# Turning the normalised tiles with DMA transposes from the ACT queue in place of PE transposes, with two alternating PSUM banks for the key product

A Trainium2 kernel in raw Bass, reviewed for correctness before it was run.

## The reference

~~~python
import numpy as np
import jax
import jax.numpy as jnp
def _softmax(x, axis=-1):
    return jax.nn.softmax(x, axis=axis)
def _gelu(x):
    return jax.nn.gelu(x, approximate=True)
def _silu(x):
    return jax.nn.silu(x)
def _sigmoid(x):
    return jax.nn.sigmoid(x)
def _layernorm(x, axis=-1, eps=1e-05):
    m = jnp.mean(x, axis=axis, keepdims=True)
    v = jnp.var(x, axis=axis, keepdims=True)
    return (x - m) / jnp.sqrt(v + eps)
def _scatter_add(tgt, idx, src, axis=0):
    return tgt.at[idx].add(src)
def _segment_sum(src, seg, n):
    return jax.ops.segment_sum(src, seg, n)
kernel_name = 'mk_gps_d1_gnn_r8_599abf'
def setup_inputs(seed: int=0):
    np.random.seed(seed)
    _w = jnp.asarray
    def _rec_inputs():
        import jax
        import jax.numpy as jnp
        _gk = jax.random.key(seed)
        x = -0.0002117 + 1 * jax.random.normal(jax.random.fold_in(_gk, 1), (6250, 512), jnp.float32)
        src = jax.random.randint(jax.random.fold_in(_gk, 2), (100000,), 0, 6250, jnp.int32)
        dst = jax.random.randint(jax.random.fold_in(_gk, 3), (100000,), 0, 6250, jnp.int32)
        _o = jnp.argsort(dst, stable=True)
        src = src[_o]
        dst = dst[_o]
        return (x, src, dst)
    x, src, dst = _rec_inputs()
    def _L0_gnn_setup():
        import jax, jax.numpy as jnp
        import numpy as np
        N = 6250
        E = 100000
        F_IN = 512
        F_OUT = 512
        key = jax.random.key(seed)
        k_feat, k_src, k_dst, k_w1, k_b1, k_w2, k_b2 = jax.random.split(key, 7)
        feat = jax.random.normal(k_feat, (N, F_IN), dtype=jnp.float32)
        src_idx = jax.random.randint(k_src, (E,), 0, N, dtype=jnp.int32)
        dst_idx = jax.random.randint(k_dst, (E,), 0, N, dtype=jnp.int32)
        deg = jax.ops.segment_sum(jnp.ones((E,), jnp.float32), dst_idx, num_segments=N)
        in_deg = jnp.maximum(deg, 1.0)
        stdv = 1.0 / np.sqrt(F_IN)
        W1 = jax.random.uniform(k_w1, (F_OUT, F_IN), jnp.float32, -stdv, stdv)
        b1 = jax.random.uniform(k_b1, (F_OUT,), jnp.float32, -stdv, stdv)
        W2 = jax.random.uniform(k_w2, (F_OUT, F_IN), jnp.float32, -stdv, stdv)
        b2 = jax.random.uniform(k_b2, (F_OUT,), jnp.float32, -stdv, stdv)
        return {'feat': feat, 'src_idx': src_idx, 'dst_idx': dst_idx, 'in_deg': in_deg, 'W1': W1, 'b1': b1, 'W2': W2, 'b2': b2}
    _L0_gnn_all = _L0_gnn_setup()
    _L0_gnn_in = {k: v for k, v in _L0_gnn_all.items() if k in ('W1', 'b1', 'W2', 'b2')}
    del _L0_gnn_all
    def _L0_mix_setup():
        import jax, jax.numpy as jnp
        import numpy as np
        NUM_HEADS = 16
        EPS = 1e-15
        key = jax.random.key(seed)
        k1, k2, k3, k4 = jax.random.split(key, 4)
        B, N, C = (4, 2048, 512)
        x = jax.random.normal(k1, (B, N, C), dtype=jnp.float32)
        qkv_weight = jax.random.normal(k2, (3 * C, C), dtype=jnp.float32) * 0.02
        proj_weight = jax.random.normal(k3, (C, C), dtype=jnp.float32) * 0.02
        proj_bias = jax.random.normal(k4, (C,), dtype=jnp.float32) * 0.02
        return {'x': x, 'qkv_weight': qkv_weight, 'proj_weight': proj_weight, 'proj_bias': proj_bias}
    _L0_mix_all = _L0_mix_setup()
    _L0_mix_in = {k: v for k, v in _L0_mix_all.items() if k in ('qkv_weight', 'proj_weight', 'proj_bias')}
    del _L0_mix_all
    def _L0_ffn_setup():
        import jax, jax.numpy as jnp
        import numpy as np
        B, S, D = (32, 512, 512)
        E, H, O, K = (8, 256, 512, 2)
        key = jax.random.key(seed)
        ks = jax.random.split(key, 5)
        sc = lambda k, shape, scale: jax.random.normal(k, shape, jnp.float32) * scale
        return {'x': sc(ks[0], (B, S, D), 1.0), 'attn_w': sc(ks[1], (D, 1), 0.05), 'attn_b': jnp.zeros((1,), jnp.float32), 'gate_w': sc(ks[2], (D, E), 0.05), 'gate_b': jnp.zeros((E,), jnp.float32), 'w1': sc(ks[3], (E, D, H), 0.02), 'b1': jnp.zeros((E, H), jnp.float32), 'w2': sc(ks[4], (E, H, O), 0.02), 'b2': jnp.zeros((E, O), jnp.float32)}
    _L0_ffn_all = _L0_ffn_setup()
    _L0_ffn_in = {k: v for k, v in _L0_ffn_all.items() if k in ('attn_w', 'attn_b', 'gate_w', 'gate_b', 'w1', 'b1', 'w2', 'b2')}
    del _L0_ffn_all
    return {'x': x, 'src': src, 'dst': dst, 'L0_gnn_W1': _L0_gnn_in['W1'], 'L0_gnn_b1': _L0_gnn_in['b1'], 'L0_gnn_W2': _L0_gnn_in['W2'], 'L0_gnn_b2': _L0_gnn_in['b2'], 'L0_mix_qkv_weight': _L0_mix_in['qkv_weight'], 'L0_mix_proj_weight': _L0_mix_in['proj_weight'], 'L0_mix_proj_bias': _L0_mix_in['proj_bias'], 'L0_ffn_attn_w': _L0_ffn_in['attn_w'], 'L0_ffn_attn_b': _L0_ffn_in['attn_b'], 'L0_ffn_gate_w': _L0_ffn_in['gate_w'], 'L0_ffn_gate_b': _L0_ffn_in['gate_b'], 'L0_ffn_w1': _L0_ffn_in['w1'], 'L0_ffn_b1': _L0_ffn_in['b1'], 'L0_ffn_w2': _L0_ffn_in['w2'], 'L0_ffn_b2': _L0_ffn_in['b2']}
def reference(x, src, dst, L0_gnn_W1, L0_gnn_b1, L0_gnn_W2, L0_gnn_b2, L0_mix_qkv_weight, L0_mix_proj_weight, L0_mix_proj_bias, L0_ffn_attn_w, L0_ffn_attn_b, L0_ffn_gate_w, L0_ffn_gate_b, L0_ffn_w1, L0_ffn_b1, L0_ffn_w2, L0_ffn_b2):
    import jax
    import jax.numpy as jnp
    def _L0_gnn_ref(feat, src_idx, dst_idx, in_deg, W1, b1, W2, b2):
        import jax, jax.numpy as jnp
        import numpy as np
        N = 6250
        E = 100000
        F_IN = 512
        F_OUT = 512
        num_dst = in_deg.shape[0]
        agg = jax.ops.segment_sum(feat[src_idx], dst_idx, num_segments=num_dst)
        ah = agg / in_deg[:, None]
        out = jnp.einsum('nf,of->no', feat[:num_dst], W1) + b1 + jnp.einsum('nf,of->no', ah, W2) + b2
        return out
    def _L0_mix_ref(x, qkv_weight, proj_weight, proj_bias):
        import jax, jax.numpy as jnp
        import numpy as np
        NUM_HEADS = 16
        EPS = 1e-15
        B, N, C = x.shape
        H = NUM_HEADS
        D = C // H
        qkv = (x @ qkv_weight.T).reshape(B, N, 3, C)
        q = jax.nn.relu(qkv[:, :, 0]).reshape(B, N, H, D)
        k = jax.nn.relu(qkv[:, :, 1]).reshape(B, N, H, D)
        v = qkv[:, :, 2].reshape(B, N, H, D)
        qf = q.astype(jnp.float32)
        kf = k.astype(jnp.float32)
        vf = v.astype(jnp.float32)
        v_pad = jnp.concatenate([vf, jnp.ones_like(vf[..., :1])], axis=-1)
        vk = jnp.einsum('bnhc,bnhd->bhcd', v_pad, kf)
        vk_q = jnp.einsum('bnhd,bhcd->bnhc', qf, vk)
        proj_input = (vk_q[..., :-1] / (vk_q[..., -1:] + EPS)).astype(x.dtype).reshape(B, N, C)
        return proj_input @ proj_weight.T + proj_bias
    def _L0_ffn_ref(x, attn_w, attn_b, gate_w, gate_b, w1, b1, w2, b2):
        import jax, jax.numpy as jnp
        import numpy as np
        B, S, D = (32, 512, 512)
        E, H, O, K = (8, 256, 512, 2)
        scores = x @ attn_w + attn_b
        aw = jax.nn.softmax(scores, axis=1)
        pooled = jnp.sum(x * aw, axis=1)
        gates = jax.nn.softmax(pooled @ gate_w + gate_b, axis=-1)
        _, idx = jax.lax.top_k(gates, K)
        mask = jnp.sum(jax.nn.one_hot(idx, E, dtype=gates.dtype), axis=-2)
        g = gates * mask
        g = g / (jnp.sum(g, axis=-1, keepdims=True) + 1e-09)
        h = jax.nn.gelu(jnp.einsum('bsd,edh->ebsh', x, w1) + b1[:, None, None, :], approximate=False)
        eo = jax.nn.gelu(jnp.einsum('ebsh,eho->ebso', h, w2) + b2[:, None, None, :], approximate=False)
        return jnp.einsum('ebso,be->bso', eo, g)
    deg = jnp.maximum(jax.ops.segment_sum(jnp.ones(dst.shape, jnp.float32), dst, num_segments=6250), 1.0)
    xn = _layernorm(x, axis=-1)
    x = x + _L0_gnn_ref(xn, src, dst, deg, L0_gnn_W1, L0_gnn_b1, L0_gnn_W2, L0_gnn_b2) + _L0_mix_ref(xn[None], L0_mix_qkv_weight, L0_mix_proj_weight, L0_mix_proj_bias)[0]
    x = x + _L0_ffn_ref(_layernorm(x, axis=-1)[None], L0_ffn_attn_w, L0_ffn_attn_b, L0_ffn_gate_w, L0_ffn_gate_b, L0_ffn_w1, L0_ffn_b1, L0_ffn_w2, L0_ffn_b2)[0]
    return x
_drawn_inputs = setup_inputs
def setup_inputs(seed=0):
    import zlib
    import numpy as np
    out = dict(_drawn_inputs(seed))
    spreads = {'L0_ffn_gate_b': (0.0, 2.0), 'L0_ffn_b1': (0.0, 0.8), 'L0_ffn_b2': (0.0, 0.1)}
    factors = {'L0_mix_qkv_weight': 8.0,
     'L0_mix_proj_weight': 8.0,
     'L0_mix_proj_bias': 3.514,
     'L0_gnn_b1': 2.777,
     'L0_gnn_b2': 2.707}
    for name, (base, spread) in spreads.items():
        noise = np.random.default_rng([zlib.crc32(name.encode()), seed]).standard_normal(out[name].shape)
        drawn = base * np.exp(spread * noise) if base else spread * noise
        out[name] = jnp.asarray(drawn.astype(out[name].dtype))
    for name, factor in factors.items():
        out[name] = (out[name] * factor).astype(out[name].dtype)
    return out
~~~

## The kernel before

This version passed the check below.

Parts that the change does not touch are left out, as marked.

~~~python
from contextlib import ExitStack
import numpy as np
import concourse.bass as bass
from concourse import mybir
F32, F16, I32, U32, I16 = mybir.dt.float32, mybir.dt.float16, mybir.dt.int32, mybir.dt.uint32, mybir.dt.int16
ALU = mybir.AluOpType
ACT = mybir.ActivationFunctionType
AX = mybir.AxisListType
P = 128
N, D, E = 6250, 512, 100000
HEAD = 32
NE, H = 8, 256
C = D // P
HC = H // P
T = (N + P - 1) // P
TAIL = N - (T - 1) * P
ROWS = T * P
BLOCKS = (E + P - 1) // P
R = 16
U = 4
NULL = U // 2
COLS = (NULL + BLOCKS + (E % P == 0) + R - 1) // R * R
ROUNDS = COLS // R
RG = R // U
OG = 6
GROUPS = COLS // U
CH = (BLOCKS + P - 1) // P
FULL = BLOCKS // P
XI = 6
NS = 3
SKEW = 0
OFF = 3
LEAD = 6
G4 = 4
NG = T // G4
EPS_LN = 1e-5
EPS_ATT = 1e-15
EPS_GATE = 1e-9
SX = 2.0 ** 10
SW = 2.0 ** 14
SK = 2.0 ** -19
SP_ = 2.0 ** 14
LOW = -1e30
FAR = 32767
# ... lines 45 to 50 left out
RAW = (9, 15, 21, 27, 33, 45)
WK, WV, PJ, WQ, G1, G2 = range(6)
EDGES = 37
KP = 28
SLOTS = 4
LAYERS = ((1, T, 0), (T, T + 3, None))
STEPS = {i: [(WV, i + 1)] for i in range(-1, 3)}
# ... lines 58 to 63 left out
ORDER = [s for i in sorted(STEPS) for s in STEPS[i]]
STEPS_ALL = len(ORDER)
# ... lines 66 to 68 left out
def raw_read(t):
    s = t + OFF
    if t >= T - NS:
        return 0
# ... lines 73 to 87 left out
def program(nc, x, src, dst, gw1, gb1, gw2, gb2, qkv_w, proj_w, proj_b, attn_w, attn_b, gate_w, gate_b,
            w1, b1, w2, b2, out):
    ctx = ExitStack()
    with ctx:
        def sb(name, shape, dt):
            return ctx.enter_context(nc.sbuf_tensor(name, shape, dt))
        table = nc.dram_tensor("table", (N, 2 * D), F16, kind="Internal").ap()
        x2_dram = nc.dram_tensor("x2_rows", (ROWS, D), F32, kind="Internal").ap()
        pt_dram = nc.dram_tensor("proj_turned", (P, C * D), F32, kind="Internal").ap()
        xT = sb("xT", [P, T, 2 * C, P], F16)
        flat = xT[:, :, :, :].rearrange("p t a n -> p (t a n)").bitcast(F32)
        def slots(first, n):
            return flat[:, first * D:(first + n) * D]
# ... lines 101 to 105 left out
        raw_dst, raw_src = raw_dst.bitcast(I32), raw_src.bitcast(I32)
        below = edges[:, 4 * CH * P:].bitcast(F16)[:, 0:CH * (T + 1)].rearrange("p (a f) -> p a f", a=CH)
        wts = sb("wts", [P, 4, 2, C, D], F16)
        wk, wq, wg1, wg2 = (wts[:, k] for k in range(4))
        wm = wk
# ... lines 111 to 114 left out
        w2s = wts[:, 3].rearrange("p a c f -> p a (c f)").rearrange("p a (e c o) -> p a e c o", e=2, c=HC)
        ring = sb("ring", [P, R, 2 * D], F16)
        ring32 = ring[:, :, :].rearrange("p a f -> p (a f)").bitcast(F32).rearrange("p (a f) -> p a f", f=D)
        xin = ring32[:, 0:XI, :]
# ... lines 119 to 125 left out
        hT = ring[:, 2 * G4:4 * G4, :].rearrange("p a f -> p (a f)").rearrange(
            "p (b a e c n) -> p b a e c n", b=2, a=2, e=2, c=HC)
        onehot = sb("onehot", [P, OG * U, P], F16)
        oh32 = onehot[:, :, :].rearrange("p a f -> p (a f)").bitcast(F32)
        plb = oh32[:, 0:C * P].rearrange("p (a f) -> p a f", a=C)
# ... lines 131 to 133 left out
        diag_m, diag_end = work[:, 1, 0:P], work[:, 11, 0:2 * P]
        k32, khl, kacc = work[:, 4], [work[:, 5 + b].bitcast(F16) for b in range(2)], work[:, 7]
        x2, xn2, acc, pT_, x_in, w32, xb, ahT_ = (work[:, k] for k in range(8))
        ah = work[:, 8:12]
        ahT, pT = (v.bitcast(F16).rearrange("p (a c n) -> p a c n", a=2, c=C) for v in (ahT_, pT_))
        pre = work[:, 0:4].rearrange("p (b e) f -> p b e f", b=2)
        act2 = work[:, 4:8].rearrange("p (b e) f -> p b e f", b=2)
# ... lines 141 to 147 left out
        ident = sb("ident", [P, P], F32)
        ident16 = sb("ident16", [P, P], F16)
        ones = sb("ones", [P, P], F32)
        hmask = sb("hmask", [P, P], F16)
        iota_t = sb("iota_t", [P, P], F32)
        zero16 = sb("zero16", [P, P], F16)
        ones16 = sb("ones16", [P, P], F16)
        iota16 = sb("iota16", [P, P], F16)
        tile_base = sb("tile_base", [P, T + 1], F32)
        first_i = sb("first_i", [P, T + 2], I32)
        first_block = sb("first_block", [P, T + 1], I32)
        least = sb("least", [P, 4], F32)
        back16 = sb("back16", [P, 1], F16)
        unsorted = sb("unsorted", [P, 1], F32)
        row0 = sb("row0", [P, 1], F32)
# ... lines 163 to 180 left out
        rstd = rstd2[:, 0]
        nmr = sb("nmr", [P, 2, 1], F32)
        kinv = sb("kinv", [P, C], F32)
        kscale = sb("kscale", [P, C], F32)
        den = sb("den", [P, D // HEAD], F32)
        den2 = sb("den2", [P, D // HEAD], F32)
        dg = sb("dg", [P, 1], F32)
        rd = sb("rd", [P, 1], F32)
        sraw = sb("sraw", [P, 1], F32)
        sm = sb("sm", [P, 2], F32)
        negm = sb("negm", [P, 1], F32)
        e2 = sb("e2", [P, 2], F32)
        lsum = sb("lsum", [P, 1], F32)
        wp = sb("wp", [P, 1], F32)
        lw = sb("lw", [P, 1], F32)
        gst = sb("gst", [P, 8], F32)
        abb = sb("abb", [P, 1], F32)
        gwt = sb("gwt", [P, C, NE], F32)
        gbb = sb("gbb", [P, NE], F32)
        pld = sb("pld", [P, 8], F32)
        lg = sb("lg", [P, NE], F32)
        gts = sb("gts", [P, NE], F32)
        top = sb("top", [P, 8], F32)
        topi = sb("topi", [P, 8], U32)
        gexp = sb("gexp", [P, 2], F32)
        b1t = sb("b1t", [P, 2, HC], F32)
        bank = [ctx.enter_context(nc.psum_tensor(f"bank{k}", [P, D], F32)) for k in range(8)]
        ps_t = bank[4][:, :].bitcast(F16).rearrange("p (q n) -> p q n", q=2 * C)
        ps_k = ps_q = bank[5]
        ps_agg, ps_deg = bank[6], bank[7]
        ps_o, ps_b, ps_ta, ps_tp, ps_tx = bank[1], bank[2], bank[3], bank[4], bank[0]
        m_bank = [bank[k] for k in (4, 1, 0, 2)]
        names = """consts ident_made dve_chain pool_chain
            edges_loaded biases_loaded biases_added small_loaded awb_loaded floats_made below_made firsts_made
            wk_turned wk_hi wk_lo diag_made spread scales_made steps_turned steps_act steps_dve pt_stored pt_loaded
            mv_made std_made nmr_made xn_made hi_made lo_made
            t_made t_taken k_made k32_made khi_made klo_made kacc_made g_made
            ksum_made ksb_made gt_hi_copied gt_lo_copied vt_made vtm_made m_made mhi_made matrix_split
            arrived released iota_made oh_made oh_used q_made w_made den_made den2_made rec_made p_made turned_ah turned_p
            turned_x2 agg_made dg_made rd_made ah_made ahT_hi ahT_lo pT_hi pT_lo lin_made xa_made x2_made x2_stored
            st2_made mv2_made std2_made rs2_made xn2_made sraw_made sc_made negm_made exp_made
            m_kept l_made accs_made acc_made x2T_hi x2T_lo xb_made x_loaded2
            best_made wp_made lw_made pooled_made plb_made logits_made lg_made gexp_made chosen
            w1_hi w1_lo w2_hi w2_lo b1_loaded b2_loaded
            z_made g32_made h_hi h_lo eo_made pre_made act_made y_made y_half x2g_loaded out_stored turn pool_turn""".split()
        s = {n: ctx.enter_context(nc.semaphore(n)) for n in names}
        wk_loaded = [ctx.enter_context(nc.semaphore(f"wk_loaded{k}")) for k in range(2)]
        w_loaded = [None] + [ctx.enter_context(nc.semaphore(f"w_loaded{k}")) for k in range(1, 6)]
        e_loaded = [ctx.enter_context(nc.semaphore(f"e_loaded{k}")) for k in range(4)]
        x_loaded = [ctx.enter_context(nc.semaphore(f"xin_loaded{k}")) for k in range(XI)]
        row_stored = [ctx.enter_context(nc.semaphore(f"row_stored{k}")) for k in range(NS)]
        slot_loaded = [ctx.enter_context(nc.semaphore(f"slot_loaded{k}")) for k in range(R)]
        block = ctx.enter_context(nc.Block())
        NCONST = 13
        def natural(t):
            if t < T - NS:
                return xT[:, t + OFF].rearrange("p a n -> p (a n)")
            return (work[:, 10], work[:, 11], awb[:, :])[t - (T - NS)].bitcast(F16)
        def stored(eng, t):
            if t >= 0:
                eng.wait_ge(row_stored[t % NS], 16 * (t // NS) + 16)
        def one(a, k):
            return a[:, bass.ds(k, 1), :].rearrange("p a f -> p (a f)")
        def tile(t):
            return xT[:, bass.ds(t, 1), :, :].rearrange("p t a n -> p (t a) n")
        def half_expert(eng, v, e, h):
            rows = w1[bass.ds(v, 1), h * D // 2:(h + 1) * D // 2, :]
# ... lines 248 to 252 left out
        def _(sp):
# ... lines 254 to 284 left out
            for t in range(XI, T + XI):
                if t < T:
                    n = TAIL if t == T - 1 else P
                    sp.wait_ge(s["xn_made"], t - XI + 1)
                    sp.wait_ge(s["hi_made"], t - XI + 1)
                    sp.dma_start(xin[0:n, t % XI, :], x[t * P:t * P + n, :]).then_inc(x_loaded[t % XI], 16)
                if t == 6:
# ... lines 292 to 307 left out
                n = TAIL if r == T - 1 else P
                sp.wait_ge(s["hi_made"], r + 1)
                sp.wait_ge(s["lo_made"], r + 1)
                stored(sp, r - NS)
                sp.dma_start(table[r * P:r * P + n, :], natural(r)[0:n, :]).then_inc(row_stored[r % NS], 16)
            sp.wait_ge(s["firsts_made"], 1)
            passes = sp.value_load(first_i[0:1, T + 1:T + 2], min_val=1, max_val=T)
# ... lines 315 to 335 left out
            def group(g):
                whole = not isinstance(g, int) or g < NG
                j = G4 if whole else 1
                after(sp, s["out_stored"], 16 * (g - 1))
                sp.sem_inc(s["turn"], 1)
                after(sp, s["x2g_loaded"], 16 * g)
                sp.dma_start(x2g[:, bass.ds(g % 2, 1), 0:j, :].rearrange("p a j f -> p (a j) f"),
# ... lines 343 to 364 left out
        def _(pool):
# ... lines 366 to 390 left out
            for i in range(KP + 1):
                if i == 16:
# ... lines 393 to 395 left out
                    pool.sem_inc(s["biases_added"], 1)
                pool.wait_ge(s["k32_made"], i + 1)
                pool.wait_ge(s["khi_made"], i + 1)
                pool.tensor_tensor(out=khl[i % 2][:, D:2 * D], in0=k32, in1=khl[i % 2][:, 0:D],
                                   op=ALU.subtract).then_inc(s["klo_made"], 1)
                after(pool, s["kacc_made"], i)
                pool.tensor_tensor(out=kacc, in0=kacc, in1=k32, op=ALU.add).then_inc(s["kacc_made"], 1)
            pool.wait_ge(s["firsts_made"], 1)
            pool.wait_ge(s["steps_act"], ORDER.index(("src", 1)) + 1)
            pool.wait_ge(s["pt_stored"], 16)
            for t in range(T - NS, T):
                stored(pool, t)
            passes = pool.value_load(first_i[0:1, T + 1:T + 2], min_val=1, max_val=T)
            def fetch(n, ap):
# ... lines 410 to 415 left out
            with pool.If(passes > 1):
                with pool.Fori(1, passes) as a:
                    with pool.Fori(0, ROUNDS) as g:
                        it = a * ROUNDS + g
                        pool.wait_ge(s["released"], (it + 1) * RG)
                        pool.sem_inc(s["turn"], 1)
                        pool.tensor_copy(idx_slots[:], src_col[:, bass.ds(g * R, R)]).then_inc(s["pool_turn"], 1)
                        pool.wait_ge(s["pool_turn"], it - ROUNDS + 1)
                        pool.sem_inc(s["turn"], 1)
                        for k in range(R):
                            fetch(k, idx_slots[:, k:k + 1])
        @block.tensor
        def _(pe):
            mm = nc.tensor.matmul
            def three(out_, wh, wl, mh, ml, n, first=True, last=True, low=None):
                for c in range(n):
                    mm(out_, wh(c), mh(c), start=first and c == 0, stop=False)
# ... lines 433 to 440 left out
            pe.wait_ge(s["diag_made"], 1)
            mm(ps_k[:, 0:1], iota_t[:], row0[:], start=True, stop=True).then_inc(s["spread"], 1)
            pe.wait_ge(s["ident_made"], 1)
            pe.wait_ge(wk_loaded[0], 16)
            pe.wait_ge(wk_loaded[1], 16)
            for c in range(C):
                for a in range(C):
                    r = nc.tensor.transpose(bank[c][:, a * P:(a + 1) * P], raw_w[WK][:, a, c * P:(c + 1) * P], ident[:])
                r.then_inc(s["wk_turned"], 1)
            pe.wait_ge(s["consts"], 2)
            pe.wait_ge(s["diag_made"], 2)
            spread(ps_k[:, 0:P], diag[:, 0:P]).then_inc(s["spread"], 1)
            def prepare(n, kind, c):
                out_ = bank[6 + n % 2]
# ... lines 455 to 459 left out
                elif kind in ("dst", "src"):
                    f = (f_dst, f_src)[kind == "src"]
                    pe.wait_ge(s["floats_made"], 1 + (kind == "src"))
                    for k in range(c * C, min(c * C + C, CH)):
                        r = nc.tensor.transpose(out_[:, k % C * P:(k % C + 1) * P], f[:, k, :], ident[:])
                elif kind == "below":
                    pe.wait_ge(s["consts"], NCONST)
# ... lines 467 to 470 left out
                else:
                    pe.wait_ge(w_loaded[kind], 16)
                    for a in range(C):
                        r = nc.tensor.transpose(out_[:, a * P:(a + 1) * P], raw_w[kind][:, a, c * P:(c + 1) * P], ident[:])
                r.then_inc(s["steps_turned"], 1)
            def group(q, t, part=None, f=None):
# ... lines 477 to 511 left out
                fa = pe.value_load(first_block[0:1, bass.ds(t, 1)], min_val=0, max_val=COLS * T - 1)
                fb = pe.value_load(first_block[0:1, bass.ds(t + 1, 1)], min_val=0, max_val=COLS * T - 1)
                return fa, fb
            def agg_first(t, fa, fb, keep):
                a, b = fa // U, fb // U
                after(pe, s["ah_made"], t)
                after(pe, s["dg_made"], t)
                with pe.If(a < b):
                    group(a, t, "first", fa % U)
                    with pe.If(a + 1 + keep < b):
                        with pe.Fori(a + 1, b - keep) as q:
                            group(q, t)
                with pe.If(a >= b):
                    mm(agg3, zero16[:], zero16[:, None, :].to_broadcast([P, C, P]), start=True, stop=False, skip_group_check=True)
                    mm(ps_deg[:, 0:1], zero16[:], ones16[:, 0:1], start=True, stop=False, skip_group_check=True)
            def agg_last(t, fb):
                group(fb // U, t, "last", fb % U)
                mm(ps_deg[:, 0:1], zero16[:], ones16[:, 0:1], start=False, stop=True, skip_group_check=True
                   ).then_inc(s["agg_made"], 1)
            def aggregate(t):
                fa, fb = blocks_of(t)
                agg_first(t, fa, fb, 0)
                agg_last(t, fb)
            pe.sem_inc(s["released"], RG)
            pe.sem_inc(s["oh_used"], OG)
            n = 0
            for i in range(-1, T + 1):
                t = i + 1
                if t < T:
                    pe.wait_ge(s["lo_made"], t + 1)
                    after(pe, s["t_taken"], t)
                    for q in range(2 * C):
                        r = nc.tensor.transpose(ps_t[:, q, :], natural(t)[:, q * P:(q + 1) * P], ident16[:])
                    r.then_inc(s["t_made"], 1)
                for kind, c in STEPS.get(i, ()):
                    prepare(n, kind, c)
                    n += 1
                if 0 <= i < T:
                    pe.wait_ge(s["t_taken"], i + 1)
                    after(pe, s["k32_made"], i)
                    after(pe, s["khi_made"], i)
                    if i == 0:
                        pe.wait_ge(s["scales_made"], 1)
                        pe.wait_ge(s["wk_hi"], C)
                        pe.wait_ge(s["wk_lo"], C)
                    three(ps_k[:, :], lambda c: xT[:, i, c, :], lambda c: xT[:, i, C + c, :],
                          lambda c: wk[:, 0, c, :], lambda c: wk[:, 1, c, :], C).then_inc(s["k_made"], 1)
                t = i - 1
                if t >= 0:
                    pe.wait_ge(s["klo_made"], t + 1)
                    kh, kl, xs = khl[t % 2][:, 0:D], khl[t % 2][:, D:2 * D], natural(t)
                    for c in range(C):
                        mm(bank[c][:, :], xs[:, c * P:(c + 1) * P], kh, start=(t == 0), stop=False)
                        mm(bank[c][:, :], xs[:, c * P:(c + 1) * P], kl, start=False, stop=False)
                        r = mm(bank[c][:, :], xs[:, D + c * P:D + (c + 1) * P], kh, start=False, stop=(t == T - 1))
                    r.then_inc(s["g_made"], 1)
            def query(t):
                after(pe, s["w_made"], t)
                three(ps_q[:, :], lambda c: tile(t)[:, c, :], lambda c: tile(t)[:, C + c, :],
                      lambda c: wq[:, 0, c, :], lambda c: wq[:, 1, c, :], C).then_inc(s["q_made"], 1)
            pe.wait_ge(s["kacc_made"], T)
            pe.wait_ge(s["t_taken"], T)
            for c in range(C):
                mm(ps_deg[:, 8 + c:9 + c], kacc[:, c * P:(c + 1) * P], ones[:, 0:1], start=True, stop=True)
            mm(bank[4][:, :], ones[:], kacc, start=True, stop=True).then_inc(s["ksum_made"], 1)
            pe.wait_ge(s["k32_made"], T)
            pe.wait_ge(s["khi_made"], T)
            query(0)
            pe.wait_ge(s["gt_hi_copied"], 2)
            pe.wait_ge(s["gt_lo_copied"], 2)
            for j in range(C):
                for c in range(C):
                    r = mm(bank[0][:, j * P:(j + 1) * P], wvT[:, c, j * P:(j + 1) * P], gt32[:, c, j * P:(j + 1) * P],
                           start=(c == 0), stop=(c == C - 1))
            r.then_inc(s["vt_made"], 1)
            pe.wait_ge(s["vtm_made"], 1)
            pe.wait_ge(s["ksb_made"], 1)
            pe.wait_ge(s["pt_loaded"], 16)
            for j in range(C):
                mm(m_bank[j][:, :], vtm[:, j, :], pT32[:, j, :], start=True, stop=True).then_inc(s["m_made"], 1)
            pe.wait_ge(s["steps_act"], STEPS_ALL)
            pe.wait_ge(s["steps_dve"], STEPS_ALL)
            pe.wait_ge(s["firsts_made"], 1)
            aggregate(SKEW)
            pe.wait_ge(s["diag_made"], 4)
            spread(bank[3][:, 0:P], diag_m).then_inc(s["spread"], 1)
            def layer(i, skew, k):
                ahead = None if skew is None else i + skew
                t = i
# ... lines 601 to 605 left out
                if real(t):
# ... lines 607 to 610 left out
                    for c in range(C):
                        r = nc.tensor.transpose(ps_ta[:, c * P:(c + 1) * P], ah[:, (k - 1) % SLOTS, c * P:(c + 1) * P], ident[:])
                    r.then_inc(s["turned_ah"], 1)
                    after(pe, s["p_made"], t + 1)
# ... lines 615 to 617 left out
                    for c in range(C):
                        r = nc.tensor.transpose(ps_tp[:, c * P:(c + 1) * P], w32[:, c * P:(c + 1) * P], ident[:])
                    r.then_inc(s["turned_p"], 1)
                if ahead is not None:
                    agg_first(ahead, fa, fb, 1)
                t = i - 1
                if real(t):
                    after(pe, s["x2_made"], t)
                    if isinstance(t, int) and t == 0:
                        pe.wait_ge(s["matrix_split"], 2)
                    three(ps_o[:, :], lambda c: tile(t)[:, c, :], lambda c: tile(t)[:, C + c, :],
                          lambda c: wg1[:, 0, c, :], lambda c: wg1[:, 1, c, :], C, last=False)
                if ahead is not None:
                    a, b = fa // U, fb // U
# ... lines 632 to 634 left out
                if real(t):
                    after(pe, s["ahT_lo"], t + 1)
                    three(ps_o[:, :], lambda c: ahT[:, 0, c, :], lambda c: ahT[:, 1, c, :],
                          lambda c: wg2[:, 0, c, :], lambda c: wg2[:, 1, c, :], C, first=False)
                if ahead is not None:
                    agg_last(ahead, fb)
                t = i - 1
                if real(t):
                    after(pe, s["pT_lo"], t + 1)
                    if isinstance(t, int) and t == 0:
                        pe.wait_ge(s["matrix_split"], C)
                    three(ps_b[:, :], lambda c: pT[:, 0, c, :], lambda c: pT[:, 1, c, :],
                          lambda c: wm[:, 0, c, :], lambda c: wm[:, 1, c, :], C).then_inc(s["lin_made"], 1)
                t = i - 2
                if real(t):
                    after(pe, s["xn2_made"], t + 1)
                    after(pe, s["x2T_lo"], t)
                    for c in range(C):
                        r = nc.tensor.transpose(ps_tx[:, c * P:(c + 1) * P], xn2[:, c * P:(c + 1) * P], ident[:])
                    r.then_inc(s["turned_x2"], 1)
            layers(pe, layer)
# ... lines 656 to 679 left out
            def hidden(g, tiles):
                for b in range(2 * HC):
# ... lines 682 to 689 left out
                    after(pe, s["g32_made"], 2 * HC * g - 2 * HC + b + 1)
                    xs = xT[:, bass.ds(g * G4, tiles), :, :]
                    three(bank[b][:, 0:tiles * P].rearrange("p (j n) -> p j n", n=P),
                          lambda c: w1s[:, 0, e, c, hc * P:(hc + 1) * P],
                          lambda c: w1s[:, 1, e, c, hc * P:(hc + 1) * P],
                          lambda c: xs[:, :, c, :], lambda c: xs[:, :, C + c, :], C, low=low).then_inc(s["z_made"], 1)
            def outs(g, tiles):
                if isinstance(g, int) and g == 0:
                    pe.wait_ge(s["w2_lo"], 2)
                after(pe, s["h_lo"], 2 * HC * g + 2 * HC)
                for j in range(tiles):
                    for e in range(2):
                        after(pe, s["pre_made"], 2 * (G4 * g + j) - 4 + e + 1)
                        hh = hT[:, bass.ds(g % 2, 1)].rearrange("p b a e c n -> p (b a) e c n")
                        three(bank[4 + 2 * (j % 2) + e][:, :],
                              lambda c: hh[:, 0, e, c, j * P:(j + 1) * P], lambda c: hh[:, 1, e, c, j * P:(j + 1) * P],
                              lambda c: w2s[:, 0, e, c, :], lambda c: w2s[:, 1, e, c, :], HC).then_inc(s["eo_made"], 1)
            hidden(0, G4)
            pe.wait_ge(s["diag_made"], 8)
# ... lines 709 to 712 left out
                hidden(g, G4)
                outs(g - 1, G4)
            hidden(NG, 1)
            outs(NG - 1, G4)
            outs(NG, 1)
        @block.scalar
        def _(act):
            F = nc.scalar.activation
            for t in range(XI):
                act.dma_start(xin[:, t, :], x[t * P:(t + 1) * P, :]).then_inc(x_loaded[t], 16)
            def normalize(n):
                t = n - 1
                if 0 <= t < T:
                    act.wait_ge(s["nmr_made"], t + 1)
                    after(act, s["lo_made"], t - 1)
                    F(xn32[:, t % 2, :], xin[:, t % XI, :], ACT.Identity, bias=nmr[:, t % 2], scale=rstd2[:, t % 2]
                      ).then_inc(s["xn_made"], 1)
                    if RAW[WK] <= t + OFF < RAW[WK] + C:
                        act.wait_ge(s["wk_turned"], C)
                    after(act, s["steps_turned"], raw_read(t))
                    F(natural(t)[:, 0:D], xin[:, t % XI, :], ACT.Identity, bias=nmr[:, t % 2], scale=rstd2[:, t % 2]
                      ).then_inc(s["hi_made"], 1)
                t = n
                if t < T:
                    act.wait_ge(s["mv_made"], t + 1)
                    F(std2[:, t % 2], mv2[:, t % 2, 1:2], ACT.Sqrt, bias=epsc[:], scale=1.0 / (SX * SX)
                      ).then_inc(s["std_made"], 1)
            def prepare(n, kind, c):
                act.wait_ge(s["steps_turned"], n + 1)
                from_ = bank[6 + n % 2]
                if kind in ("scale", "below"):
                    act.wait_ge(s["steps_act"], n)
                    act.sem_inc(s["steps_act"], 1)
                elif kind in ("dst", "src"):
                    col = (dst_col, src_col)[kind == "src"]
                    w = min(C * P, BLOCKS - c * C * P)
                    act.wait_ge(s["consts"], NCONST)
                    F(col[:, NULL + c * C * P:NULL + c * C * P + w], from_[:, 0:w], ACT.Copy).then_inc(s["steps_act"], 1)
                elif kind == WV:
                    F(wvT[:, c, :], from_[:, :], ACT.Copy).then_inc(s["steps_act"], 1)
                elif kind == PJ:
                    F(park[:, c, :], from_[:, :], ACT.Copy).then_inc(s["steps_act"], 1)
                else:
                    w, col = {WQ: (wq, Q_), G1: (wg1, W_), G2: (wg2, W_)}[kind]
                    act.wait_ge(s["scales_made"], 2)
                    F(w[:, 0, c, :], from_[:, :], ACT.Copy, scale=scale[:, col:col + 1]).then_inc(s["steps_act"], 1)
                if (kind, c) == (PJ, C - 1):
                    act.wait_ge(s["steps_act"], n + 1)
                    act.dma_start(pt_dram[:, :], park.rearrange("p a f -> p (a f)")).then_inc(s["pt_stored"], 16)
            def keep_ah(t, k):
                act.wait_ge(s["rd_made"], t + 1)
                after(act, s["turned_ah"], t - SLOTS + 1)
                F(ah[:, k % SLOTS, :], ps_agg[:, :], ACT.Copy, scale=rd[:]).then_inc(s["ah_made"], 1)
            act.wait_ge(s["consts"], 2)
            for n in range(LEAD - 1):
                normalize(n)
            act.wait_ge(s["scales_made"], 1)
            for c in range(C):
                act.wait_ge(s["wk_turned"], c + 1)
                F(wk[:, 0, c, :], bank[c][:, :], ACT.Copy, scale=scale[:, K_:K_ + 1]).then_inc(s["wk_hi"], 1)
            normalize(LEAD - 1)
            done = 0
            for i in range(-1, T):
                t = i + 1
                if t < T:
                    act.wait_ge(s["t_made"], t + 1)
                    after(act, s["g_made"], t - OFF + 1)
                    stored(act, t - OFF)
                    F(xT[:, t, :, :], ps_t, ACT.Copy).then_inc(s["t_taken"], 1)
                for n in norm_slots(i):
                    normalize(n)
                for kind, c in STEPS.get(i, ()):
                    prepare(done, kind, c)
                    done += 1
                if i == 14:
                    act.wait_ge(s["edges_loaded"], 144)
                    F(f_dst, raw_dst, ACT.Copy).then_inc(s["floats_made"], 1)
                    F(f_src, raw_src, ACT.Copy).then_inc(s["floats_made"], 1)
                if i >= 0:
                    act.wait_ge(s["k_made"], i + 1)
                    after(act, s["klo_made"], i)
                    after(act, s["kacc_made"], i)
                    F(k32, ps_k[:, :], ACT.Relu, scale=SK).then_inc(s["k32_made"], 1)
                    after(act, s["g_made"], i - 1)
                    F(khl[i % 2][:, 0:D], ps_k[:, :], ACT.Relu, scale=SK).then_inc(s["khi_made"], 1)
            act.wait_ge(s["pt_stored"], 16)
            act.dma_start(pT32.rearrange("p a f -> p (a f)"), pt_dram[:, :]).then_inc(s["pt_loaded"], 16)
            act.wait_ge(s["g_made"], T)
            act.wait_ge(s["klo_made"], T)
            act.wait_ge(s["kacc_made"], T)
            for c in range(2):
                F(gt32[:, c, :], bank[c][:, :], ACT.Copy).then_inc(s["gt_hi_copied"], 1)
            stored(act, T - 1)
            act.dma_start(awb[:], attn_w.rearrange("(a n) b -> a (n b)", a=1).to_broadcast([P, D])
                          ).then_inc(s["awb_loaded"], 16)
            act.wait_ge(s["vt_made"], 1)
            act.dma_start(x_in, x[0:P, :]).then_inc(s["x_loaded2"], 16)
            act.wait_ge(s["scales_made"], 3)
            for j in range(C):
                F(wm[:, 0, j, :], m_bank[j][:, :], ACT.Copy, scale=kscale[:, j:j + 1]).then_inc(s["mhi_made"], 1)
            keep_ah(SKEW, SKEW)
            def layer(i, skew, k):
                t = i - 3
                if real(t):
                    after(act, s["turned_x2"], t + 1)
                    F(tile(t)[:, 0:C, :], ps_tx[:, :].rearrange("p (c n) -> p c n", c=C), ACT.Copy).then_inc(s["x2T_hi"], 1)
                t = i - 2
                if real(t):
                    after(act, s["mv2_made"], t + 1)
                    after(act, s["rs2_made"], t)
                    F(std, mv[:, 1:2], ACT.Sqrt, bias=epsc[:], scale=1.0 / (SX * SX)).then_inc(s["std2_made"], 1)
                t = i - 1
                if real(t):
                    after(act, s["turned_ah"], t + 1)
                    F(ahT[:, 0], ps_ta[:, :].rearrange("p (c n) -> p c n", c=C), ACT.Copy).then_inc(s["ahT_hi"], 1)
                    after(act, s["turned_p"], t + 1)
                    F(pT[:, 0], ps_tp[:, :].rearrange("p (c n) -> p c n", c=C), ACT.Copy, scale=SP_).then_inc(s["pT_hi"], 1)
                t = i - 2
                if real(t):
# ... lines 832 to 834 left out
                    after(act, s["acc_made"], t)
                    F(acc, acc, ACT.Copy, scale=e2[:, 0:1]).then_inc(s["accs_made"], 1)
                    after(act, s["x2_stored"], 16 * t)
                    after(act, s["x2_made"], t + 1)
# ... lines 839 to 856 left out
            for e, col in enumerate((W1_, V1_)):
                act.wait_ge(s["scales_made"], 4 + e)
                F(w1s[:, 0, e], w1raw[:, e], ACT.Copy, scale=scale[:, col:col + 1]).then_inc(s["w1_hi"], 1)
            def hidden(g, n):
                for b in range(2 * HC):
# ... lines 862 to 870 left out
                    hh = hT[:, bass.ds(g % 2, 1)].rearrange("p b a e c n -> p (b a) e c n")
                    F(hh[:, 0, e, hc, 0:n], g32[b][:, 0:n], ACT.Copy, scale=scale[:, HB_:HB_ + 1]).then_inc(s["h_hi"], 1)
            def outs(g, tiles):
                for j in range(tiles):
# ... lines 875 to 881 left out
            for e in range(2):
                F(w2s[:, 0, e], w2raw[:, e], ACT.Copy, scale=scale[:, W2_:W2_ + 1]).then_inc(s["w2_hi"], 1)
            hidden(1, G4 * P)
            outs(0, G4)
# ... lines 886 to 892 left out
        def _(dve):
            V = nc.vector
# ... lines 895 to 913 left out
            def normalize(n):
# ... lines 915 to 923 left out
                if 0 <= t < T:
                    dve.wait_ge(s["xn_made"], t + 1)
                    dve.wait_ge(s["hi_made"], t + 1)
                    V.tensor_tensor(natural(t)[:, D:2 * D], xn32[:, t % 2, :], natural(t)[:, 0:D],
                                    ALU.subtract).then_inc(s["lo_made"], 1)
                t = n
                if t < T:
# ... lines 931 to 974 left out
            def match(t):
# ... lines 976 to 979 left out
                after(dve, s["iota_made"], t + 1)
                dve.sem_inc(s["turn"], 1)
                with dve.Fori(a, b + 1) as q:
                    dve.wait_ge(s["oh_used"], q + t + 1)
# ... lines 984 to 987 left out
            def degrees(t):
# ... lines 989 to 992 left out
                V.reciprocal(rd[:], dg[:]).then_inc(s["rd_made"], 1)
            V.memset(row0[:], 0.0).then_inc(s["turn"], 1)
            link(V.memset(iota_t[:, 0:1], 0.0))
            link(V.memset(row0[0:1, :], 1.0))
# ... lines 997 to 1002 left out
            dve.wait_ge(s["spread"], 1)
            link(V.tensor_copy(rowi[:], ps_k[:, 0:1]))
            link(V.tensor_scalar(ident[:], iota_t[:], rowi[:], None, ALU.is_equal))
            link(V.tensor_copy(ident16[:], ident[:]))
# ... lines 1007 to 1031 left out
            for i in range(-1, T):
# ... lines 1033 to 1047 left out
                if i > KP:
                    dve.wait_ge(s["k32_made"], i + 1)
                    dve.wait_ge(s["khi_made"], i + 1)
                    V.tensor_tensor(khl[i % 2][:, D:2 * D], k32, khl[i % 2][:, 0:D], ALU.subtract
                                    ).then_inc(s["klo_made"], 1)
                    dve.wait_ge(s["kacc_made"], i)
                    V.tensor_tensor(kacc, kacc, k32, ALU.add).then_inc(s["kacc_made"], 1)
            dve.wait_ge(s["g_made"], T)
            V.tensor_copy(gt32[:, 2, :], bank[2][:, :]).then_inc(s["gt_lo_copied"], 1)
            dve.wait_ge(s["ksum_made"], 1)
# ... lines 1058 to 1323 left out
_INS = ['x', 'src', 'dst', 'L0_gnn_W1', 'L0_gnn_b1', 'L0_gnn_W2', 'L0_gnn_b2', 'L0_mix_qkv_weight',
        'L0_mix_proj_weight', 'L0_mix_proj_bias', 'L0_ffn_attn_w', 'L0_ffn_attn_b', 'L0_ffn_gate_w',
        'L0_ffn_gate_b', 'L0_ffn_w1', 'L0_ffn_b1', 'L0_ffn_w2', 'L0_ffn_b2']
def kernel(**inputs):
# ... lines 1328 to 1331 left out
    for name in _INS:
        a = np.ascontiguousarray(inputs[name])
        arrays[f"in_{name}"] = a
        args.append(nc.dram_tensor(f"in_{name}", a.shape, mybir.dt.from_np(a.dtype), kind="ExternalInput").ap())
    args.append(nc.dram_tensor("out_x", (N, D), F32, kind="ExternalOutput").ap())
# ... lines 1337 to 1340 left out
~~~

## The change

The first pass needs each normalised fp16 tile in both row and transposed layout. The transposed copy used to cost eight PE transposes into a PSUM bank and one wide ACT copy per tile. This version has the ACT queue issue one SBUF-to-SBUF DMA transpose per tile, kept about two tiles ahead of the key product. PE and ACT lose that work, and the freed bank 4 becomes a second accumulator, so that K of one tile can be computed while ACT still evacuates K of the tile before.

~~~diff
--- before.py
+++ after.py
@@ -204,18 +204,18 @@
         topi = sb("topi", [P, 8], U32)
         gexp = sb("gexp", [P, 2], F32)
         b1t = sb("b1t", [P, 2, HC], F32)
         bank = [ctx.enter_context(nc.psum_tensor(f"bank{k}", [P, D], F32)) for k in range(8)]
-        ps_t = bank[4][:, :].bitcast(F16).rearrange("p (q n) -> p q n", q=2 * C)
         ps_k = ps_q = bank[5]
         ps_agg, ps_deg = bank[6], bank[7]
         ps_o, ps_b, ps_ta, ps_tp, ps_tx = bank[1], bank[2], bank[3], bank[4], bank[0]
+        k_bank = lambda i: bank[5 - i % 2]
         m_bank = [bank[k] for k in (4, 1, 0, 2)]
         names = """consts ident_made dve_chain pool_chain
             edges_loaded biases_loaded biases_added small_loaded awb_loaded floats_made below_made firsts_made
             wk_turned wk_hi wk_lo diag_made spread scales_made steps_turned steps_act steps_dve pt_stored pt_loaded
             mv_made std_made nmr_made xn_made hi_made lo_made
-            t_made t_taken k_made k32_made khi_made klo_made kacc_made g_made
+            t_turned k_made k32_made khi_made klo_made kacc_made g_made
             ksum_made ksb_made gt_hi_copied gt_lo_copied vt_made vtm_made m_made mhi_made matrix_split
             arrived released iota_made oh_made oh_used q_made w_made den_made den2_made rec_made p_made turned_ah turned_p
             turned_x2 agg_made dg_made rd_made ah_made ahT_hi ahT_lo pT_hi pT_lo lin_made xa_made x2_made x2_stored
             st2_made mv2_made std2_made rs2_made xn2_made sraw_made sc_made negm_made exp_made
@@ -535,27 +535,20 @@
             pe.sem_inc(s["released"], RG)
             pe.sem_inc(s["oh_used"], OG)
             n = 0
             for i in range(-1, T + 1):
-                t = i + 1
-                if t < T:
-                    pe.wait_ge(s["lo_made"], t + 1)
-                    after(pe, s["t_taken"], t)
-                    for q in range(2 * C):
-                        r = nc.tensor.transpose(ps_t[:, q, :], natural(t)[:, q * P:(q + 1) * P], ident16[:])
-                    r.then_inc(s["t_made"], 1)
                 for kind, c in STEPS.get(i, ()):
                     prepare(n, kind, c)
                     n += 1
                 if 0 <= i < T:
-                    pe.wait_ge(s["t_taken"], i + 1)
-                    after(pe, s["k32_made"], i)
-                    after(pe, s["khi_made"], i)
+                    pe.wait_ge(s["t_turned"], 16 * i + 16)
+                    after(pe, s["k32_made"], i - 1)
+                    after(pe, s["khi_made"], i - 1)
                     if i == 0:
                         pe.wait_ge(s["scales_made"], 1)
                         pe.wait_ge(s["wk_hi"], C)
                         pe.wait_ge(s["wk_lo"], C)
-                    three(ps_k[:, :], lambda c: xT[:, i, c, :], lambda c: xT[:, i, C + c, :],
+                    three(k_bank(i)[:, :], lambda c: xT[:, i, c, :], lambda c: xT[:, i, C + c, :],
                           lambda c: wk[:, 0, c, :], lambda c: wk[:, 1, c, :], C).then_inc(s["k_made"], 1)
                 t = i - 1
                 if t >= 0:
                     pe.wait_ge(s["klo_made"], t + 1)
@@ -569,9 +562,9 @@
                 after(pe, s["w_made"], t)
                 three(ps_q[:, :], lambda c: tile(t)[:, c, :], lambda c: tile(t)[:, C + c, :],
                       lambda c: wq[:, 0, c, :], lambda c: wq[:, 1, c, :], C).then_inc(s["q_made"], 1)
             pe.wait_ge(s["kacc_made"], T)
-            pe.wait_ge(s["t_taken"], T)
+            pe.wait_ge(s["khi_made"], T - 1)
             for c in range(C):
                 mm(ps_deg[:, 8 + c:9 + c], kacc[:, c * P:(c + 1) * P], ones[:, 0:1], start=True, stop=True)
             mm(bank[4][:, :], ones[:], kacc, start=True, stop=True).then_inc(s["ksum_made"], 1)
             pe.wait_ge(s["k32_made"], T)
@@ -736,8 +729,15 @@
                 if t < T:
                     act.wait_ge(s["mv_made"], t + 1)
                     F(std2[:, t % 2], mv2[:, t % 2, 1:2], ACT.Sqrt, bias=epsc[:], scale=1.0 / (SX * SX)
                       ).then_inc(s["std_made"], 1)
+            def turn(t):
+                if t < T:
+                    act.wait_ge(s["hi_made"], t + 1)
+                    act.wait_ge(s["lo_made"], t + 1)
+                    after(act, s["g_made"], t - OFF + 1)
+                    stored(act, t - OFF)
+                    act.dma_start_transpose(xT[:, t, :, :], natural(t)).then_inc(s["t_turned"], 16)
             def prepare(n, kind, c):
                 act.wait_ge(s["steps_turned"], n + 1)
                 from_ = bank[6 + n % 2]
                 if kind in ("scale", "below"):
@@ -772,14 +772,11 @@
                 F(wk[:, 0, c, :], bank[c][:, :], ACT.Copy, scale=scale[:, K_:K_ + 1]).then_inc(s["wk_hi"], 1)
             normalize(LEAD - 1)
             done = 0
             for i in range(-1, T):
-                t = i + 1
-                if t < T:
-                    act.wait_ge(s["t_made"], t + 1)
-                    after(act, s["g_made"], t - OFF + 1)
-                    stored(act, t - OFF)
-                    F(xT[:, t, :, :], ps_t, ACT.Copy).then_inc(s["t_taken"], 1)
+                if i < 0:
+                    turn(0)
+                    turn(1)
                 for n in norm_slots(i):
                     normalize(n)
                 for kind, c in STEPS.get(i, ()):
                     prepare(done, kind, c)
@@ -791,11 +788,12 @@
                 if i >= 0:
                     act.wait_ge(s["k_made"], i + 1)
                     after(act, s["klo_made"], i)
                     after(act, s["kacc_made"], i)
-                    F(k32, ps_k[:, :], ACT.Relu, scale=SK).then_inc(s["k32_made"], 1)
+                    F(k32, k_bank(i)[:, :], ACT.Relu, scale=SK).then_inc(s["k32_made"], 1)
                     after(act, s["g_made"], i - 1)
-                    F(khl[i % 2][:, 0:D], ps_k[:, :], ACT.Relu, scale=SK).then_inc(s["khi_made"], 1)
+                    F(khl[i % 2][:, 0:D], k_bank(i)[:, :], ACT.Relu, scale=SK).then_inc(s["khi_made"], 1)
+                    turn(i + 2)
             act.wait_ge(s["pt_stored"], 16)
             act.dma_start(pT32.rearrange("p a f -> p (a f)"), pt_dram[:, :]).then_inc(s["pt_loaded"], 16)
             act.wait_ge(s["g_made"], T)
             act.wait_ge(s["klo_made"], T)
~~~

## The check

The check is the build for the chip, then a run in the instruction-level simulator with its race detector on. The run must end, and the outputs must be finite and agree with the reference within bounds. The ways it can end:

A. it passes
B. a data race: two accesses to the same memory (SBUF, PSUM or DRAM) that nothing orders, a PSUM bank conflict among them
C. a semaphore race: a wait that different increments can meet, or an increment or clear that is not ordered with a wait and can change what the wait sees
D. deadlock or hang: instructions wait on each other for ever, whether the build finds the cycle, the simulator stops, or the run times out
E. NaN or inf turns up in an output or on the way
F. wrong values: finite, but they differ from the reference by more than the check allows
G. a read of memory that was never written or still holds another tile's data, or an access out of bounds
H. the build refuses the kernel: no space, an operand or instruction that the hardware rules do not allow, or a check of the builder such as low-precision accumulation
I. the chip stops the program with an error

## The review, before the run

**Completion count of the transposes (least trust).** Every `turn(t)` ends in `.then_inc(s["t_turned"], 16)`, on one semaphore for all 49 tiles. The only waiter is PE: `pe.wait_ge(s["t_turned"], 16 * i + 16)`.

At i = -1, ACT issues `turn(0)` and `turn(1)` back to back. Between them it waits only on `hi_made` and `lo_made`; the `g_made` and `stored` waits are inactive for t < 3. Two DMAs are therefore in flight on one counter when PE waits for 16.

That 16 can come from tile 0, from tile 1, or from a mix such as 9 + 7. Nothing makes all of tile 0's increments land before tile 1's first. The Trainium skill (DMA: Bandwidth & Descriptors) says completion is not FIFO per issuing engine and asks for one semaphore per in-flight slot.

The pattern repeats on every trip. `turn(i + 1)` is issued at the end of ACT iteration i-1, after K(i-1) only. When PE waits for 16(i+1), up to 16(i+2) may have been posted. Only the last wait, 784 at i = 48, is exact.

If the wait is met early, K(i) reads an `xT[:, i]` that is still being written. The guard on reusing slot t+3 is also weakened, because it relies on K having proved the transpose finished.

The rest of the kernel avoids this:
- `x_loaded` has one semaphore per `XI` slot.
- `row_stored` has one per `NS` slot, with `stored(sp, r - NS)` before each issue.
- `slot_loaded` has one per ring slot.
- `edges_loaded` is waited on at 144, which looks like a full total.

`t_turned` breaks that discipline.

**Key banks: safe.** `k_bank(i)` is bank 5 for even i and bank 4 for odd i. K(i) waits for `k32_made` and `khi_made` at i-1, so tile i-2, the last user of that bank, has been read twice. PE and ACT are then on different banks.

**Bank 4 after the loop: safe.** The last odd tile is 47. `khi_made` >= T-1 = 48 covers its second read, and `kacc_made` = T implies the first. `query(0)` on bank 5 still waits for both counts at T.

**Slot reuse in `xT`: safe, given exact counts.** Slot t holds `natural(t-3)`. Its readers, once both halves are made, are:
- G, covered by `g_made` >= t-2;
- the table store, covered by `stored(act, t - OFF)`;
- its own transpose, which finishes before K(t-3), and K(t-3) precedes G(t-3) on PE.

Source and destination of one transpose are three slots apart, or in `work`/`awb` for the last three tiles. The later `awb` load waits for `g_made` = T.

**Producers: safe.** ACT waits for its own `hi_made` and DVE's `lo_made` at t+1 before issuing the DMA.

**Deadlock: none found.** `turn(i + 2)` needs `g_made` >= i. That is G(i-1), which PE runs after K(i) and which needs only `klo_made` = i. `turn(i + 2)` stands where the old ACT copy for that tile stood; only `turn(1)` moves earlier, and the normalisation already runs ahead of it.

**Transpose rules.** The dtype is fp16, there are 128 partitions, the destination is SBUF and the queue is HWDGE. In the code shown, all transposes use the ACT stream, so the two-stream corruption does not arise. The needed layout is `xT[p, a, n] = natural[n, a*128 + p]`. The three-dimensional destination leaves a smaller risk that the builder refuses it or orders the blocks differently.

**Numerics and initialisation.** Bits are only moved. The tail tile is a full 128-row `natural`, as before. The change introduces no new unwritten read.

**Removed names.** The visible uses of `t_made`, `t_taken` and `ps_t` are all gone; a leftover in an omitted line is unlikely.

Chances: A 19%, B 6%, C 62%, D 2%, E 1%, F 3%, G 1%, H 5%, I 1%.
Forecast: C.

## The result

The version failed with a semaphore race.

~~~text
SemaphoreRace: PE (I-3442) waits for semaphore $129 t_turned >= 16, which can be met by Activation (I-11310) (incremented it to 16) and also by Activation (I-11313) (incremented it to 32): on hardware the wait may pass after either.
~~~

## The repair

A later version passed the same check. Against the failing version:

~~~diff
--- before.py
+++ after.py
@@ -208,34 +208,35 @@
         ps_k = ps_q = bank[5]
         ps_agg, ps_deg = bank[6], bank[7]
         ps_o, ps_b, ps_ta, ps_tp, ps_tx = bank[1], bank[2], bank[3], bank[4], bank[0]
         k_bank = lambda i: bank[5 - i % 2]
         m_bank = [bank[k] for k in (4, 1, 0, 2)]
         names = """consts ident_made dve_chain pool_chain
             edges_loaded biases_loaded biases_added small_loaded awb_loaded floats_made below_made firsts_made
             wk_turned wk_hi wk_lo diag_made spread scales_made steps_turned steps_act steps_dve pt_stored pt_loaded
             mv_made std_made nmr_made xn_made hi_made lo_made
-            t_turned k_made k32_made khi_made klo_made kacc_made g_made
+            k_made k32_made khi_made klo_made kacc_made g_made
             ksum_made ksb_made gt_hi_copied gt_lo_copied vt_made vtm_made m_made mhi_made matrix_split
             arrived released iota_made oh_made oh_used q_made w_made den_made den2_made rec_made p_made turned_ah turned_p
             turned_x2 agg_made dg_made rd_made ah_made ahT_hi ahT_lo pT_hi pT_lo lin_made xa_made x2_made x2_stored
             st2_made mv2_made std2_made rs2_made xn2_made sraw_made sc_made negm_made exp_made
             m_kept l_made accs_made acc_made x2T_hi x2T_lo xb_made x_loaded2
             best_made wp_made lw_made pooled_made plb_made logits_made lg_made gexp_made chosen
             w1_hi w1_lo w2_hi w2_lo b1_loaded b2_loaded
             z_made g32_made h_hi h_lo eo_made pre_made act_made y_made y_half x2g_loaded out_stored turn pool_turn""".split()
         s = {n: ctx.enter_context(nc.semaphore(n)) for n in names}
         wk_loaded = [ctx.enter_context(nc.semaphore(f"wk_loaded{k}")) for k in range(2)]
         w_loaded = [None] + [ctx.enter_context(nc.semaphore(f"w_loaded{k}")) for k in range(1, 6)]
         e_loaded = [ctx.enter_context(nc.semaphore(f"e_loaded{k}")) for k in range(4)]
         x_loaded = [ctx.enter_context(nc.semaphore(f"xin_loaded{k}")) for k in range(XI)]
         row_stored = [ctx.enter_context(nc.semaphore(f"row_stored{k}")) for k in range(NS)]
         slot_loaded = [ctx.enter_context(nc.semaphore(f"slot_loaded{k}")) for k in range(R)]
+        turned = [ctx.enter_context(nc.semaphore(f"tile_turned{k}")) for k in range(2)]
         block = ctx.enter_context(nc.Block())
         NCONST = 13
         def natural(t):
             if t < T - NS:
                 return xT[:, t + OFF].rearrange("p a n -> p (a n)")
             return (work[:, 10], work[:, 11], awb[:, :])[t - (T - NS)].bitcast(F16)
         def stored(eng, t):
             if t >= 0:
                 eng.wait_ge(row_stored[t % NS], 16 * (t // NS) + 16)
@@ -534,19 +535,19 @@
                 agg_last(t, fb)
             pe.sem_inc(s["released"], RG)
             pe.sem_inc(s["oh_used"], OG)
             n = 0
             for i in range(-1, T + 1):
                 for kind, c in STEPS.get(i, ()):
                     prepare(n, kind, c)
                     n += 1
                 if 0 <= i < T:
-                    pe.wait_ge(s["t_turned"], 16 * i + 16)
+                    pe.wait_ge(turned[i % 2], 16 * (i // 2) + 16)
                     after(pe, s["k32_made"], i - 1)
                     after(pe, s["khi_made"], i - 1)
                     if i == 0:
                         pe.wait_ge(s["scales_made"], 1)
                         pe.wait_ge(s["wk_hi"], C)
                         pe.wait_ge(s["wk_lo"], C)
                     three(k_bank(i)[:, :], lambda c: xT[:, i, c, :], lambda c: xT[:, i, C + c, :],
                           lambda c: wk[:, 0, c, :], lambda c: wk[:, 1, c, :], C).then_inc(s["k_made"], 1)
                 t = i - 1
@@ -730,19 +731,19 @@
                     act.wait_ge(s["mv_made"], t + 1)
                     F(std2[:, t % 2], mv2[:, t % 2, 1:2], ACT.Sqrt, bias=epsc[:], scale=1.0 / (SX * SX)
                       ).then_inc(s["std_made"], 1)
             def turn(t):
                 if t < T:
                     act.wait_ge(s["hi_made"], t + 1)
                     act.wait_ge(s["lo_made"], t + 1)
                     after(act, s["g_made"], t - OFF + 1)
                     stored(act, t - OFF)
-                    act.dma_start_transpose(xT[:, t, :, :], natural(t)).then_inc(s["t_turned"], 16)
+                    act.dma_start_transpose(xT[:, t, :, :], natural(t)).then_inc(turned[t % 2], 16)
             def prepare(n, kind, c):
                 act.wait_ge(s["steps_turned"], n + 1)
                 from_ = bank[6 + n % 2]
                 if kind in ("scale", "below"):
                     act.wait_ge(s["steps_act"], n)
                     act.sem_inc(s["steps_act"], 1)
                 elif kind in ("dst", "src"):
                     col = (dst_col, src_col)[kind == "src"]
                     w = min(C * P, BLOCKS - c * C * P)
~~~

## Which parts matter

Each of these was run through the same check:

- only the part of the repair at lines 233 to 233 (from `block = ctx.enter_context(nc.Block())`) of the failing version: failed with a semaphore race, as before
- the repair without its part at lines 217 to 217 (from `t_turned k_made k32_made khi_made klo_made kacc_made g_made`) of the failing version: passed the check

## Why

**The fault.** All tile transposes raise one counter:

`act.dma_start_transpose(xT[:, t, :, :], natural(t)).then_inc(s["t_turned"], 16)`

PE reads that counter as if tiles finished in issue order:

`pe.wait_ge(s["t_turned"], 16 * i + 16)`

**How the message arises.** A threshold of 16 occurs only at i = 0. At i = -1, ACT runs `turn(0)` and `turn(1)` back to back. For t = 0 and 1, `turn` waits only on `hi_made` and `lo_made`, because the `g_made` and `stored` waits do not yet bind. Neither call waits for a transpose to complete.

`turn(2)` comes at the end of ACT trip 0, behind `act.wait_ge(s["k_made"], i + 1)`. It therefore follows K(0), which follows the wait in question. So exactly two increments can meet that wait, those of `turn(0)` and `turn(1)`. These are the two Activation instructions in the message, which brought the counter to 16 and to 32. The message does not say which one belongs to which tile, but either way 16 does not mean that tile 0 has landed.

**Later trips.** When PE waits for 16i + 16, `turn(i + 1)` may already be in flight, since ACT issues it after K(i-1). The counter can then reach 16i + 32. Only i = 48 has nothing ahead of it, because T = 49. The tool stopped at the first wait, so the later ones rest on reading.

**What the repair does.** It declares two semaphores, `turned`, and uses `turned[t % 2]` for the increment and `pe.wait_ge(turned[i % 2], 16 * (i // 2) + 16)` for the wait. After tile i, the next increment on the same semaphore is that of `turn(i + 2)`. ACT issues it only after `k_made` >= i + 1, that is, after K(i), which PE runs after its wait for tile i. Likewise, for i >= 2, `turn(i)` is issued only after K(i-2), whose wait already consumed the previous count of that semaphore. So each semaphore has at most one transpose in flight, and each threshold can be met by one tile only. The last thresholds are 400 (tile 48) and 384 (tile 47).

This is a cure and not a silencing: the wait now proves that tile i itself has landed. Two semaphores suffice because the code never runs more than two transposes ahead.

**Which parts decide.** The declaration of `turned` alone failed with the same race, because nothing used it yet. The repair without the deletion of `t_turned` from `names` passed, so that deletion is tidying. The remaining parts, the wait and the increment, carry the cure together with the declaration they need. Changing only one of the two was not run.

**Not settled.** The message concerns the wait, not data; no run shows `xT[:, i]` actually read too early. The passing version keeps the same transpose operands and the alternating `k_bank`, so nothing there failed this check.

## On a chip

It can do harm: PE may start K(0), and later K(i) up to i = 47, on an `xT` tile still being written, which can give wrong sums with no error. This rests on the Trainium skill's page "DMA: Bandwidth & Descriptors", which says that two DMAs in flight on one semaphore can fill each other's count and reports stale reads seen that way on trn2. This kernel was not run on a chip.

## The review in hindsight

The review forecast C and named the right line. The deciding step was to count how many transposes can be in flight when PE waits: "Two DMAs are therefore in flight on one counter when PE waits for 16." It first checked that the `g_made` and `stored` waits in `turn` are inactive for t < 3. It then carried the count through the loop to 16(i+2) and found the one exact wait, 784 at i = 48.

Setting `t_turned` beside `x_loaded`, `row_stored` and `slot_loaded`, which are split by slot, confirmed the break in discipline.

Its remaining doubt, that the builder might refuse the three-dimensional destination or order its blocks differently, is closed by the repaired version. That version passed with the same `dma_start_transpose` operands. No flaw appears in the argument that decided the forecast.

## What to carry to other kernels

When work moves from a compute engine to a DMA queue, recheck every running-count wait on its results: DMAs from one engine need not complete in issue order. Count how many DMAs can be in flight on a semaphore when a wait for a partial total is reached; if it is more than one, give each in-flight slot its own semaphore. Then check that the next DMA on a slot's semaphore is issued only after a wait for that semaphore's earlier count has passed, as `k_made` ensures here.
